# A change to a kernel

A Trainium2 kernel in raw Bass. Each change is traced through the code before it is run; then its result is given, and at the end why.

## The inputs

From the reference program:

~~~python
kernel_name = 'mk_gnn_resnorm_d4_gnn_r32_c984d5'
~~~

The reference program's inputs, by name, type and shape:

~~~text
x: float32 [3125, 32]
src: int32 [100000]
dst: int32 [100000]
edge_type_86: int32 [100000]
L0_gnn_weight: float32 [16, 32, 32]
L0_gnn_w_comp: float32 [86, 16]
L0_gnn_self_loop_weight: float32 [32, 32]
L0_gnn_A1_w: float32 [32, 32]
L0_gnn_A1_b: float32 [32]
L0_gnn_A2_w: float32 [32, 32]
L0_gnn_A2_b: float32 [32]
L0_gnn_rel_emb: float32 [86, 32]
L2_gnn_attn_w: float32 [64]
~~~

## The kernel

This version passes the check below. Parts that the changes do not touch are left out, as marked.

~~~python
from contextlib import ExitStack
from math import sqrt
import concourse.bass as bass
from concourse import mybir
F32, I32 = mybir.dt.float32, mybir.dt.int32
BF16, F16, FP8, U8 = mybir.dt.bfloat16, mybir.dt.float16, mybir.dt.float8e4, mybir.dt.uint8
ALU, ACT, AX = mybir.AluOpType, mybir.ActivationFunctionType, mybir.AxisListType
P = 128
NODES, FEAT = 3125, 32
BLOCKS = -(-NODES // P)
NODES_PAD = BLOCKS * P
EDGES = 100000
TILES = -(-EDGES // P)
RELS, BASES = 86, 16
ROW = 64
BANK = 512
CHUNKS = [(c, min(BANK, NODES - c)) for c in range(0, NODES, BANK)]
PER_BANK = BANK // ROW
STEPS, ALPHA = 10, 0.1
SLOPE, EPS = 0.01, 1e-5
# ... lines 21 to 23 left out
GROUP = 16
GROUPS = -(-NODES // GROUP)
# ... lines 26 to 31 left out
SPAN = PART * GROUP
COLS = GROUPS * GROUP
ADJ_COLS = BLOCKS * P
# ... lines 35 to 40 left out
NOWHERE = NODES_PAD - 1
assert NOWHERE >= (GROUPS + AHEAD) * GROUP
ROWS_BY_SCALAR = 3
PAIRS = BLOCKS * GROUP
assert TURNS * UNROLL == GROUPS and PAIRS <= BANK and WINDOW % RUN == 0
MIXES = BASES + 1
REL_COLS = FEAT + BASES
MIXES_AT_ONCE = 4
MIX_STEPS = -(-MIXES // MIXES_AT_ONCE)
DST_AT = 96
SIDE = DST_AT + GROUP
ADJ_MAX = 16
PARTS = 2 * FEAT + 1
PART_SCALE = 128.0
# ... lines 55 to 60 stand in the diff
ROWS_GATHERED = {P_REL: 3, P_SUM: 1, P_MAX: 2, P_SOFT: 2, P_OUTDEG: 0, P_PROP: 1}
SUM_COLS = {P_REL: FEAT, P_SUM: FEAT + 1, P_SOFT: FEAT + 1, P_OUTDEG: 1, P_PROP: FEAT}
def rows_of(b):
    return min(P, NODES - b * P)
class Chain:
    def __init__(self, eng, sem):
        self.eng, self.sem, self.count, self.loops = eng, sem, 0, []
    def value(self):
        total = self.count
        for var, per_turn, _, _ in self.loops:
            total = var * per_turn + total
        return total
    def link(self, instruction):
        self.step(instruction)
        self.wait()
# ... lines 76 to 82 left out
    def leave(self):
        _, per_turn, turns, start = self.loops.pop()
        assert self.count - start == per_turn, (self.count - start, per_turn)
        self.count = start + turns * per_turn
class Carver:
    def __init__(self, whole, words):
        self.whole, self.words, self.at = whole, words, 0
    def cut(self, cols, dt=F32, n=P, n0=0):
        size = {F32: 4, I32: 4, BF16: 2, F16: 2, FP8: 1}[dt]
        words = -(-cols * size // 4)
        ap = self.whole[n0:n0 + n, self.at:self.at + words]
        self.at += words
        assert self.at <= self.words, (self.at, self.words)
        return (ap if dt == F32 else ap.bitcast(dt))[:, 0:cols]
def gnn(nc, x_pad, edges, weight, w_comp, w_comp_t, self_loop, a1_t, a2_t, rel_emb, attn_w, out):
    ctx = ExitStack()
    with ctx:
        def sb(name, shape, dt=F32):
            return ctx.enter_context(nc.sbuf_tensor(name, shape, dt))
        def sem(name):
            return ctx.enter_context(nc.semaphore(name))
# ... lines 104 to 110 left out
        agg = sb("agg", [P, BLOCKS, FEAT + 1])
        work = sb("work", [P, BLOCKS, FEAT])
        stat = sb("stat", [P, 4, BLOCKS])
        src_norm = sb("src_norm", [P, BLOCKS])
        dst_norm = sb("dst_norm", [P, BLOCKS])
        aggT_parts = sb("aggT", [FEAT + 1, SPAN + COLS])
        aggT = aggT_parts[:, SPAN:SPAN + COLS]
# ... lines 118 to 121 left out
        attn = sb("attn", [P, 2 * FEAT])
        mix = sb("mix", [P, MIXES, FEAT])
        rel_side = sb("rel_side", [DST_AT, REL_COLS])
        ident = sb("ident", [P, P])
        ident_bf = sb("ident_bf", [P, P], BF16)
        ones = sb("ones", [P, P])
        eps = sb("eps", [P, 1])
        pair_no = sb("pair_no", [P, PAIRS], F16)
# ... lines 130 to 134 left out
        flag_parts = sb("flag_parts", [P, 4])
        ADJ_WORDS = -(-BLOCKS * ADJ_COLS // 4)
        adj_words = sb("adj_words", [P, ADJ_WORDS])
        adj = adj_words[:, :].bitcast(FP8)[:, 0:BLOCKS * ADJ_COLS].rearrange("p (b n) -> p b n", b=BLOCKS)
        adj_bytes = adj_words[:, :].bitcast(U8)[:, 0:BLOCKS * ADJ_COLS].rearrange("p (b n) -> p b n", b=BLOCKS)
        old = Carver(adj_words, ADJ_WORDS)
        node_no, hot, top_g = old.cut(NODES), old.cut(NODES), old.cut(NODES)
        rel_row, prod_g = old.cut(REL_ROW), old.cut(FEAT * FEAT).rearrange("p (o i) -> p o i", o=FEAT)
        last_row = old.cut(BLOCKS * ROW).rearrange("p (b c) -> p b c", b=BLOCKS)
        lastT = old.cut(NODES_PAD, n=FEAT)
# ... lines 145 to 147 left out
        zeros = old.cut(BANK)
# ... lines 149 to 151 left out
        ARENA = 21650
        arena = sb("arena", [P, ARENA])
        prep = Carver(arena, ARENA)
        xT = prep.cut(NODES_PAD, n=FEAT + 1)
        checked = prep.cut(PER_ROW * EDGE_COLS, I32, n=ROWS_CHECKED).rearrange("p (e c) -> p e c", c=EDGE_COLS)
        unsorted = prep.cut(PER_ROW, n=ROWS_CHECKED)
        run_last = prep.cut(RUNS, n=ROWS_CHECKED)
        below = prep.cut(WINDOWS * RUNS, n=ROWS_CHECKED).rearrange("p (g r) -> p g r", r=RUNS)
        runs_below = prep.cut(WINDOWS + 1, n=ROWS_CHECKED)
        q_parts = prep.cut(BLOCKS * 3 * FEAT, BF16).rearrange("p (b j f) -> p b j f", b=BLOCKS, j=3)
# ... lines 162 to 167 stand in the diff
        def per_slot(groups=UNROLL, dt=F32):
            return sweep.cut(groups * SLOTS, dt).rearrange("p (u k) -> p u k", u=groups)
        block_of, row_of, inside = per_slot(PART, I32), per_slot(PART, I32), per_slot(PART)
        dst_off, pair_of, row_f, rel_f, score, weight_e = [per_slot() for _ in range(6)]
        coeff = sweep.cut(UNROLL * SLOTS * MIXES).rearrange("p (u k m) -> p u k m", u=UNROLL, k=SLOTS)
# ... lines 173 to 182 left out
        turn_fp8 = sweep.cut(2 * BLOCKS * SPAN, FP8)
        turn_adj = turn_fp8.rearrange("p (h b n) -> p h b n", h=2, b=BLOCKS)
        turn_bytes = turn_fp8.bitcast(U8).rearrange("p (h b n) -> p h b n", h=2, b=BLOCKS)
        square_sums = sweep.cut(GROUPS + 1)
        COUNTS, TURNED, FETCHED, MIXED, MOVED = [bank * BANK for bank in (0, 2, 4, 5, 7)]
        dense = Carver(arena, ARENA)
        parts = dense.cut(2 * BLOCKS * (PARTS + 1), F16).rearrange("p (s b c) -> p s b c", s=2, b=BLOCKS)
        restart = dense.cut(BLOCKS * FEAT).rearrange("p (b f) -> p b f", b=BLOCKS)
# ... lines 191 to 211 stand in the diff
            return ps[0:n, at:at + cols]
        def ps_blocks(cols, b0, b1, n=P):
            return ps[0:n, b0 * ROW:b1 * ROW].rearrange("p (b c) -> p b c", c=ROW)[:, :, 0:cols]
        RUNS_AT = 7 * BANK
        def sum_at(n, k):
            return k * BANK if n == 0 else (SET + (n - 1) % SUM_BANKS) * BANK + k * SUM_AT
# ... lines 218 to 242 left out
        sweep_steps, scalar_turns = sem("sweep_steps"), sem("scalar_turns")
        flags_counted, flags_summed = sem("flags_counted"), sem("flags_summed")
        dense_steps = sem("dense_steps")
        layer_sums, layer_nodes, layer_copied = sem("layer_sums"), sem("layer_nodes"), sem("layer_copied")
        d_root_in, d_root_out = sem("d_root_in"), sem("d_root_out")
# ... lines 248 to 259 stand in the diff
        embedding_in = sem("embedding_in")
        relations_out = sem("relations_out")
        table_ready = [sem(f"table_ready_{p}") for p in range(6)]
        table_stored = sem("table_stored")
# ... lines 264 to 279 left out
        nth_sum = {p: n + 1 for n, p in enumerate(summed)}
# ... lines 281 to 292 left out
        def _(sp):
# ... lines 294 to 367 left out
        def _(pool):
# ... lines 369 to 434 left out
        def _(pe):
            pe.wait_ge(inputs_loaded, 16 * LOADS)
            pe.wait_ge(constants_made, CONSTANTS)
            for b in range(BLOCKS):
                mm = nc.tensor.matmul(ps[0:FEAT, b * P:(b + 1) * P], x[:, b, :], ident[:], start=True, stop=True)
                if b % 4 == 3 or b == BLOCKS - 1:
                    mm.then_inc(xT_out, 1)
            pe.wait_ge(cleared, 2)
            for b in range(BLOCKS):
                if b % 4 == 0:
                    pe.wait_ge(xT_ready, b // 4 + 1)
                mm = nc.tensor.matmul(ps_block(b, 2 * FEAT), xT[:, b * P:(b + 1) * P], a12[:], start=True, stop=True)
                if b % PER_BANK == PER_BANK - 1 or b == BLOCKS - 1:
                    mm.then_inc(projected, 1)
# ... lines 449 to 451 left out
            def run_sweep():
                for s, n in ((pairs_used, 2), (mixed_used, UNROLL), (per_edge_out, UNROLL), (moved_out, 1)):
                    pe.sem_inc(s, n)
                def transpose_side(i, u):
                    pe.wait_ge(side_hot_ready, i * UNROLL + (u + 1))
                    pe.wait_ge(side_hotT_copied, i * UNROLL + (u + 1))
                    for k in range(SLOTS):
                        mm = nc.tensor.matmul(ps[0:SIDE, TURNED + k * P:TURNED + (k + 1) * P],
                                              side_hot[:, u % UNROLL, k, :], ident_bf[:], start=True, stop=True)
                    mm.then_inc(side_hotT_out, 1)
                def fetch_per_edge(i, u):
# ... lines 463 to 467 left out
                    for k in range(SLOTS):
                        for j in range(3):
                            mm = nc.tensor.matmul(ps[:, FETCHED + k * REL_COLS:FETCHED + (k + 1) * REL_COLS],
                                                  side_hotT[:, u % 2, k * P:(k + 1) * P], side[:, s, j, :],
                                                  start=(j == 0), stop=(j == 2))
                    mm.then_inc(per_edge_out, 1)
                def count_pairs(i, u):
# ... lines 475 to 478 left out
                    for k in range(SLOTS):
                        mm = nc.tensor.matmul(ps[:, at:at + PAIRS], row_hot[:, u % 2, k, :], pair_hot[:, u % 2, k, :],
                                              start=(k == 0), stop=(k == SLOTS - 1))
                    mm.then_inc(pairs_used, 1)
                def sum_mixed(i, u):
# ... lines 484 to 486 left out
                    for k in range(SLOTS):
                        q = k % 4
                        mm = nc.tensor.matmul(ps[q * FEAT:(q + 1) * FEAT, at:at + GROUP * MIXES],
                                              xp[:, u % PART, k, 0:FEAT], mixed[:, u % 2, k].rearrange("p d m -> p (d m)"),
                                              start=(k < 4), stop=(k + 4 >= SLOTS), tile_position=(0, q * FEAT))
                    mm.then_inc(mixed_used, 1)
                def times_bases(i, h, mixes):
# ... lines 494 to 496 left out
                    for m in mixes:
                        mm = nc.tensor.matmul(ps[0:FEAT, MOVED:MOVED + SPAN], mix[:, m, :], sumsT[:, at:at + SPAN, m],
                                              start=(m == 0), stop=(m == MIXES - 1))
                    if m == MIXES - 1:
                        mm.then_inc(moved_out, 1)
# ... lines 502 to 517 left out
                nc.tensor.matmul(ps[:, 0:1], ones[:], flag_parts[:, 0:1], start=True, stop=True)\
                  .then_inc(flags_summed, 1)
            def run_dense():
                def to_nodes(cols, nth):
                    for b in range(BLOCKS):
                        if b % 4 == 0:
                            pe.wait_ge(layer_copied, (nth - 1) * len(CHUNKS) + b // 4 + 1)
                        mm = nc.tensor.matmul(ps_block(b, cols, rows_of(b)), aggT[0:cols, b * P:b * P + rows_of(b)],
                                              ident[0:cols, 0:cols], start=True, stop=True)
                    mm.then_inc(layer_nodes, 1)
                def neighbour_sum(before, half, cols):
                    for n in range(SETS):
                        blocks = range(n * SET, min((n + 1) * SET, BLOCKS))
                        if n > SUM_BANKS:
                            pe.wait_ge(set_read, before + (n - SUM_BANKS + 1))
                            pe.sem_inc(tensor_turns, 1)
                        spans = [(0, EARLY), (EARLY, BLOCKS)] if n == 0 else [(0, BLOCKS)]
                        for first, last in spans:
                            for j in blocks:
                                at = sum_at(n, j % SET)
                                for b in range(first, last):
                                    if n == 0 and j == 0 and b % SET == 0:
                                        pe.wait_ge(parts_ready, before + (b // SET + 1))
                                        pe.sem_inc(tensor_turns, 1)
                                    mm = nc.tensor.matmul(ps[:, at:at + cols], adj[:, b, j * P:(j + 1) * P],
                                                          parts[:, half, b, 0:cols],
                                                          start=(b == 0), stop=(b == BLOCKS - 1))
# ... lines 545 to 575 stand in the diff
            def run_general():
                for c in range(FEAT * FEAT // BANK):
                    mm = nc.tensor.matmul(ps[0:RELS, c * BANK:(c + 1) * BANK], wc[:], wb[:, c * BANK:(c + 1) * BANK],
                                          start=True, stop=True)
                mm.then_inc(relations_out, 1)
                pe.sem_inc(tile_done, 1)
                def edge_sums(p, tile):
                    cols = SUM_COLS[p]
                    for c, w in CHUNKS:
                        nc.tensor.matmul(ps[0:cols, c:c + w], zeros[:, 0:cols], zeros[:, 0:w], start=True, stop=False)
                    with pe.Fori(0, TILES) as t:
                        pe.wait_ge(tile_ready, t + tile + 1)
                        for c, w in CHUNKS:
                            mm = nc.tensor.matmul(ps[0:cols, c:c + w], val[:, 0:cols], hot[:, c:c + w],
                                                  start=False, stop=False)
                        mm.then_inc(tile_done, 1)
                    for c, w in CHUNKS:
                        mm = nc.tensor.matmul(ps[0:cols, c:c + w], zeros[:, 0:cols], zeros[:, 0:w], start=False, stop=True)
                    mm.then_inc(sums_out, 1)
                def to_nodes(p, nth):
                    pe.wait_ge(sums_copied, nth)
                    cols = SUM_COLS[p]
                    for b in range(BLOCKS):
                        mm = nc.tensor.matmul(ps_block(b, cols, rows_of(b)), aggT[0:cols, b * P:b * P + rows_of(b)],
                                              ident[0:cols, 0:cols], start=True, stop=True)
                    mm.then_inc(nodes_out, 1)
                def top_to_nodes(nth):
                    pe.wait_ge(top_ready, nth)
                    for b in range(BLOCKS):
                        n = rows_of(b)
                        mm = nc.tensor.matmul(ps[0:n, b * P:(b + 1) * P], top_g[:, b * P:b * P + n], ident[:],
                                              start=True, stop=True)
                    mm.then_inc(top_out, 1)
                for p in range(P_PROP):
# ... lines 610 to 613 left out
                    if p == P_REL:
# ... lines 615 to 617 left out
                        for b in range(BLOCKS):
                            mm = nc.tensor.matmul(ps[0:FEAT, b * P:(b + 1) * P], last_row[:, b, 0:FEAT], ident[:],
                                                  start=True, stop=True)
                        mm.then_inc(lastT_out, 1)
                        pe.wait_ge(lastT_ready, 1)
                        for b in range(BLOCKS):
                            mm = nc.tensor.matmul(ps_block(b, FEAT), lastT[:, b * P:(b + 1) * P], sl[:],
                                                  start=True, stop=True)
                        mm.then_inc(current_out, 1)
# ... lines 627 to 634 left out
        def _(act):
# ... lines 636 to 638 left out
            for nth, c in enumerate(range(0, NODES_PAD, BANK)):
                w = min(BANK, NODES_PAD - c)
                act.wait_ge(xT_out, nth + 1)
                a.copy(xT[0:FEAT, c:c + w], ps[0:FEAT, c:c + w]).then_inc(xT_ready, 1)
            for nth, b in enumerate(range(0, BLOCKS, PER_BANK)):
                e = min(b + PER_BANK, BLOCKS)
                act.wait_ge(projected, nth + 1)
# ... lines 646 to 649 left out
            def run_sweep():
# ... lines 651 to 653 left out
                def make_rows(i, u):
# ... lines 655 to 658 left out
                    for k in range(ROWS_BY_SCALAR):
                        last = a.activation(row_hot[:, h, k, :], row_no[:], ACT.Square, bias=row_f[:, s, k:k + 1],
                                            scale=-1.0)
# ... lines 662 to 664 left out
                    a.activation(hot_rows, hot_rows, ACT.Relu, bias=1.0, scale=-1.0).then_inc(row_hot_ready, 1)
                def copy_side(i, u):
                    act.wait_ge(side_hotT_out, i * UNROLL + (u + 1))
                    act.wait_ge(per_edge_out, i * UNROLL + (u + UNROLL - 1))
                    a.copy(side_hotT[:, u % 2, :], ps[0:SIDE, TURNED:TURNED + WINDOW]).then_inc(side_hotT_copied, 1)
                def copy_per_edge(i, u):
                    act.wait_ge(per_edge_out, i * UNROLL + (u + UNROLL + 1))
                    act.wait_ge(mixed_ready, i * UNROLL + max(u, 1))
                    a.copy(per_edge[:, u % 2].rearrange("p k c -> p (k c)"),
                           ps[:, FETCHED:FETCHED + SLOTS * REL_COLS]).then_inc(per_edge_copied, 1)
                def copy_adj(i, u):
# ... lines 676 to 685 left out
                    a.activation(turn_adj[:, s // PART, :, d0:d0 + GROUP],
                                 ps[:, at:at + PAIRS].rearrange("p (b d) -> p b d", d=GROUP), ACT.Copy,
                                 saturate=False).then_inc(adj_copied, 1)
                def copy_sums(i, u):
# ... lines 690 to 693 left out
                    a.copy(sumsT[:, u * GROUP:(u + 1) * GROUP, :].rearrange("p d m -> p (d m)"),
                           ps[:, at:at + GROUP * MIXES]).then_inc(sumsT_copied, 1)
                def move_adj(i, h):
                    act.wait_ge(adj_copied, i * UNROLL + (h * PART + PART + 2))
                    act.sem_inc(scalar_turns, 1)
                    a.activation(adj_bytes[:, :, bass.ds(i * (2 * SPAN) + h * SPAN, SPAN)], turn_bytes[:, h],
                                 ACT.Copy).then_inc(adj_moved, 1)
                def move_sums(i, h):
                    act.wait_ge(moved_out, i * 2 + (h + 3))
                    act.sem_inc(scalar_turns, 1)
                    a.copy(aggT_parts[0:FEAT, bass.ds(i * (2 * SPAN) + (h + 1) * SPAN, SPAN)],
                           ps[0:FEAT, MOVED:MOVED + SPAN])\
# ... lines 706 to 712 left out
                with act.Fori(0, TURNS) as i:
                    for u in range(UNROLL):
                        act.wait_ge(score_ready, i * UNROLL + (UNROLL + u + 1))
                        a.activation(weight_e[:, u, :], score[:, u, :], ACT.Tanh, scale=1.0 / sqrt(FEAT))\
# ... lines 717 to 726 left out
                move_sums(TURNS, -1)
            def run_dense():
                def root(nth):
                    act.wait_ge(d_root_in, nth)
                    a.activation(stat[:, 2, :], stat[:, 1, :], ACT.Sqrt, bias=eps[:], scale=1.0 / FEAT)\
# ... lines 732 to 759 stand in the diff
                    act.wait_ge(score_out, t + 1)
                    nc.scalar.activation(score_g[:, 1:2], score_g[:, 0:1], ACT.Tanh, scale=1.0 / sqrt(FEAT))\
                       .then_inc(weight_out, 1)
                for n in (1, 2):
                    act.wait_ge(root_in, n)
                    nc.scalar.activation(stat[:, 2, :], stat[:, 1, :], ACT.Sqrt, bias=eps[:], scale=1.0 / FEAT)\
                       .then_inc(root_out, 1)
                with act.Fori(0, TILES) as t:
                    act.wait_ge(score_out, t + (TILES + 1))
                    nc.scalar.activation(score_g[:, 1:2], score_g[:, 0:1], ACT.Exp).then_inc(weight_out, 1)
                act.wait_ge(root_in, 3)
                nc.scalar.activation(stat[:, 2, :], stat[:, 1, :], ACT.Sqrt, bias=eps[:], scale=1.0 / FEAT)\
# ... lines 772 to 776 left out
                nc.scalar.activation(stat[:, 2, :], stat[:, 1, :], ACT.Sqrt, bias=eps[:], scale=1.0 / FEAT)\
# ... lines 778 to 780 left out
        def _(dve):
# ... lines 782 to 784 left out
            def spread(per_node, cols):
                return per_node.unsqueeze(2).to_broadcast([P, BLOCKS, cols])
            def norm_start(link):
                link(v.tensor_reduce(stat[:, 0, :], x[:], AX.X, ALU.add))
                link(v.tensor_scalar(stat[:, 0, :], stat[:, 0, :], -1.0 / FEAT, None, ALU.mult))
                link(v.tensor_tensor(x[:], x[:], spread(stat[:, 0, :], FEAT), ALU.add))
                link(v.tensor_tensor(work[:], x[:], x[:], ALU.mult))
                link(v.tensor_reduce(stat[:, 1, :], work[:], AX.X, ALU.add))
            def norm_end(link):
                link(v.reciprocal(stat[:, 3, :], stat[:, 2, :]))
                link(v.tensor_tensor(x[:], x[:], spread(stat[:, 3, :], FEAT), ALU.mult))
            def split(link, whole, rest, to):
                link(v.tensor_copy(to[0], whole))
                link(v.tensor_tensor(rest, whole, to[0], ALU.subtract))
                link(v.tensor_copy(to[1], rest))
                link(v.tensor_tensor(to[2], rest, to[1], ALU.subtract))
            v.memset(rel_side[:], 0.0).then_inc(cleared, 1)
            for tile, value in ((agg, 0.0), (eps, EPS), (stat, 0.0), (ones, 1.0), (flag_parts, 0.0)):
# ... lines 803 to 807 left out
            link(v.tensor_tensor(unsorted, checked[:, :, 1], checked[:, :, 3], ALU.is_gt))
            link(v.tensor_reduce(runs_below[:, WINDOWS:WINDOWS + 1], unsorted, AX.X, ALU.add))
            link(v.tensor_copy(run_last, checked.rearrange("p (r e) c -> p r (e c)", e=RUN)
                               [:, :, (RUN - 1) * EDGE_COLS + 1]))
            n = [ROWS_CHECKED, WINDOWS, RUNS]
            link(v.tensor_tensor(below, run_last.unsqueeze(1).to_broadcast(n),
# ... lines 814 to 819 stand in the diff
            dve.sem_inc(parts_split, 1)
            dve.wait_ge(side_loaded, 32)
            split(link, rel_side[:], split_rest[0:DST_AT, 0:REL_COLS], [rel_parts[:, j, :] for j in range(3)])
            dve.wait_ge(runs_summed, 1)
            link(v.tensor_copy(found[:, 0:WINDOWS + 1], ps[0:1, RUNS_AT:RUNS_AT + WINDOWS + 1]))
            link(v.tensor_scalar(window_at[0:1, 0:WINDOWS], found[:, 0:WINDOWS], float(RUN), None, ALU.mult))
            link(v.tensor_tensor(flag_parts[0:1, 1:2], found[:, 1:2], found[:, 0:1], ALU.subtract))
            span = unsorted[0:1, 0:GROUPS]
            link(v.tensor_tensor(span, found[:, 1:GROUPS + 1], found[:, 0:GROUPS], ALU.subtract))
# ... lines 829 to 834 stand in the diff
            dve.wait_ge(parts_stored, 32)
            dve.wait_ge(rows_stored, 16)
            dve.sem_inc(flag_ready, 1)
            def run_sweep():
# ... lines 839 to 841 left out
                link(v.tensor_copy(side[0:DST_AT], rel_parts.unsqueeze(1).to_broadcast([DST_AT, UNROLL, 3, REL_COLS])))
# ... lines 843 to 848 left out
                def decode(i, h):
# ... lines 850 to 858 left out
                    step(v.tensor_tensor(off, dst, first_dst[:, bass.ds(i * UNROLL + h * PART, PART)].unsqueeze(2)
                                         .to_broadcast([P, PART, SLOTS]), ALU.subtract))
                    chain.wait()
                    step(v.tensor_copy(row_f[:, own, :], row_of))
                    step(v.tensor_scalar(hot, off, 0.0, None, ALU.is_ge))
# ... lines 864 to 866 left out
                    step(v.scalar_tensor_tensor(out=pair, in0=block_of, scalar=float(GROUP), in1=off,
                                                op0=ALU.mult, op1=ALU.add))
# ... lines 869 to 892 left out
                def score_edges(i, u):
# ... lines 894 to 896 left out
                    v.tensor_reduce(score[:, u, :], product, AX.X, ALU.add).then_inc(score_ready, 1)
                def make_mixed(i, u):
# ... lines 899 to 905 left out
                    v.tensor_tensor(mixed[:, u % 2], side_hot[:, u, :, DST_AT:SIDE].unsqueeze(3).to_broadcast(n),
                                    coeff[:, u].unsqueeze(2).to_broadcast(n), ALU.mult).then_inc(mixed_ready, 1)
# ... lines 908 to 929 left out
                link(v.tensor_reduce(flag_parts[:, 1:2], square_sums, AX.X, ALU.max))
                link(v.tensor_scalar(flag_parts[:, 0:1], flag_parts[:, 1:2], float(ADJ_MAX ** 2), None, ALU.is_gt))
                dve.sem_inc(flags_counted, 1)
                dve.wait_ge(flags_summed, 1)
                link(v.tensor_scalar(flag_parts[0:1, 3:4], ps[0:1, 0:1], 1.0, None, ALU.min))
                link(v.tensor_copy(flags[0:1, 1:2], flag_parts[0:1, 3:4]))
            def run_dense():
                chain = Chain(dve, dense_steps)
                link = chain.link
                def layer_norm(nth):
                    norm_start(link)
                    dve.sem_inc(d_root_in, 1)
                    dve.wait_ge(d_root_out, nth)
                    norm_end(link)
                def to_agg(cols, nth):
                    dve.wait_ge(layer_nodes, nth)
                    for b in range(0, BLOCKS - 1, PER_BANK):
                        link(v.tensor_copy(agg[:, b:b + PER_BANK, 0:cols], ps_blocks(cols, b, b + PER_BANK)))
                    n = rows_of(BLOCKS - 1)
                    link(v.tensor_copy(agg[0:n, BLOCKS - 1:BLOCKS, 0:cols], ps_blocks(cols, BLOCKS - 1, BLOCKS, n)))
                def chunk_blocks(c):
                    b0 = CHUNKS[c][0] // P
                    return b0, min(b0 + 4, BLOCKS), P if c + 1 < len(CHUNKS) else rows_of(BLOCKS - 1)
                def set_blocks(n):
                    return n * SET, min((n + 1) * SET, BLOCKS)
                def summed(n, cols):
                    b0, b1 = set_blocks(n)
                    to_next = BANK if n == 0 else SUM_AT
                    blocks = ps[:, sum_at(n, 0):sum_at(n, 0) + SET * to_next].rearrange("p (k c) -> p k c", c=to_next)
                    return blocks[:, 0:b1 - b0, cols]
                def both_parts(n):
                    return summed(n, slice(0, 2 * FEAT)).rearrange("p k (h f) -> p k f h", h=2)
# ... lines 962 to 967 stand in the diff
                layer_norm(1)
                for n in range(SETS):
                    b0, b1 = set_blocks(n)
                    link(v.tensor_scalar(parts[:, 1, b0:b1, HIGH], x[:, b0:b1, :], PART_SCALE, None, ALU.mult))
                    link(v.scalar_tensor_tensor(out=parts[:, 1, b0:b1, LOW], in0=x[:, b0:b1, :], scalar=PART_SCALE,
                                                in1=parts[:, 1, b0:b1, HIGH], op0=ALU.mult, op1=ALU.subtract))
                    dve.sem_inc(parts_ready, 1)
                for n in range(SETS):
                    b0, b1 = set_blocks(n)
                    dve.wait_ge(set_summed, n + 1)
                    link(v.tensor_reduce(work[:, b0:b1, :], both_parts(n), AX.X, ALU.add))
                    link(v.tensor_scalar(dst_norm[:, b0:b1].unsqueeze(2), summed(n, COUNT), 1.0, None, ALU.max))
                    dve.sem_inc(set_read, 1)
                    link(v.scalar_tensor_tensor(out=x[:, b0:b1, :], in0=work[:, b0:b1, :], scalar=1.0 / PART_SCALE,
                                                in1=x[:, b0:b1, :], op0=ALU.mult, op1=ALU.add))
                layer_norm(2)
                def own_scores(half, to):
# ... lines 985 to 1058 stand in the diff
                    b0, b1 = set_blocks(n)
                    link(v.tensor_copy(parts[:, half, b0:b1, HIGH], work[:, b0:b1, :]))
                    link(v.tensor_tensor(parts[:, half, b0:b1, LOW], work[:, b0:b1, :], parts[:, half, b0:b1, HIGH],
                                         ALU.subtract))
# ... lines 1063 to 1065 left out
                def propagate(before, half):
                    for n in range(SETS):
                        b0, b1 = set_blocks(n)
                        new = work[:, b0:b1, :]
                        dve.wait_ge(set_summed, before + (n + 1))
                        link(v.tensor_reduce(new, both_parts(n), AX.X, ALU.add))
                        dve.sem_inc(set_read, 1)
                        link(v.tensor_tensor(new, new, keep[:, b0:b1].unsqueeze(2).to_broadcast([P, b1 - b0, FEAT]),
                                             ALU.mult))
                        link(v.tensor_tensor(new, new, restart[:, b0:b1, :], ALU.add))
# ... lines 1076 to 1081 left out
                link(v.tensor_tensor(work[:], work[:], spread(unscale, FEAT), ALU.mult))
                link(v.tensor_tensor(x[:], x[:], work[:], ALU.add))
                layer_norm(5)
                dve.sem_inc(result_ready, 1)
            def run_general():
                chain = Chain(dve, general_steps)
                link = chain.link
                def layer_norm(_, roots):
                    norm_start(link)
                    dve.sem_inc(root_in, 1)
                    dve.wait_ge(root_out, roots)
                    norm_end(link)
                def sums_to_nodes(p, nth):
                    cols = SUM_COLS[p]
                    dve.wait_ge(sums_out, nth)
# ... lines 1097 to 1099 left out
                    dve.wait_ge(nodes_out, nth)
# ... lines 1101 to 1106 left out
                def top_to_nodes(nth):
                    dve.sem_inc(top_ready, 1)
                    dve.wait_ge(top_out, nth)
# ... lines 1110 to 1304 left out
~~~

## The check

Each version is built for the chip and then run in the instruction-level simulator with its race detector on. The run must end, and the outputs must be finite and agree with the reference within bounds. A version can fail by a data race, a semaphore race, a deadlock, NaN or inf, wrong values, a read of memory that it has not written, or a refusal by the build. The simulator fills memory that was never written with NaN and refuses most reads of bytes that still belong to an earlier tile.

## Change 1, to the kernel above

~~~diff
--- before.py
+++ after.py
@@ -55,6 +55,11 @@
 SET = 4
 SETS = -(-BLOCKS // SET)
 SUM_AT = 72
+SOFT = FEAT + 1
+SOFT_SCALE = 8192.0
+SOFT_PER_BANK = 7
+MASKS = 4
+SRC_NORM_MAX, DST_NORM_MAX = 0.945, 100.0
 SUM_BANKS = 8 - SET
 EARLY = 5 * SET
 P_REL, P_SUM, P_MAX, P_SOFT, P_OUTDEG, P_PROP = range(6)
@@ -162,6 +167,7 @@
         rel_parts = prep.cut(3 * REL_COLS, BF16, n=DST_AT).rearrange("p (j c) -> p j c", j=3)
         split_rest = prep.cut(BLOCKS * FEAT)
         found = prep.cut(WINDOWS + 1, n=1)
+        norm_parts = prep.cut(2 * FEAT + 4, n=1)
         sweep = Carver(arena, ARENA)
         side = sweep.cut(UNROLL * 3 * REL_COLS, BF16, n=SIDE).rearrange("p (u j c) -> p u j c", u=UNROLL, j=3)
         window = sweep.cut(UNROLL * SLOTS * EDGE_COLS, I32).rearrange("p (u k c) -> p u k c", u=UNROLL, k=SLOTS)
@@ -191,21 +197,19 @@
         keep, unscale = dense.cut(BLOCKS), dense.cut(BLOCKS)
         counted = dense.cut(NODES, BF16)
         src_count = dense.cut(BLOCKS)
-        s_src, s_src_small, s_dst, s_max, level = [dense.cut(BLOCKS) for _ in range(5)]
+        s_src, s_dst, least, level, top = [dense.cut(BLOCKS) for _ in range(5)]
+        by_src = dense.cut(2 * BLOCKS).rearrange("p (e b) -> p e b", e=2)
+        by_dst = dense.cut(2 * BLOCKS).rearrange("p (e b) -> p e b", e=2)
         spread_of = dense.cut(4)
-        keep_at = dense.at
-        row1, row2 = dense.cut(NODES), dense.cut(NODES)
-        shared_at = dense.at
-        diag1, diag2 = dense.cut(NODES_PAD), dense.cut(NODES_PAD)
-        dense.at = keep_at
-        top = dense.cut(NODES)
-        dense.at = shared_at
-        PIECES = [(0, 2 * BANK), (2 * BANK, 2 * BANK), (4 * BANK, NODES - 4 * BANK)]
-        EXP_BUFFERS = 4
-        exps = dense.cut(EXP_BUFFERS * 2 * PIECES[-1][1]).rearrange("p (s e c) -> p s e c", s=EXP_BUFFERS, e=2)
-        def exp_pieces():
-            for n in range(BLOCKS * len(PIECES)):
-                yield (n, n % EXP_BUFFERS, n // len(PIECES)) + PIECES[n % len(PIECES)]
+        score_row = dense.cut(NODES_PAD)
+        zero_row = dense.cut(SOFT_PER_BANK * 2 * SOFT, F16)
+        scaled = dense.cut(2 * BLOCKS * SOFT).rearrange("p (e b c) -> p e b c", e=2, b=BLOCKS)
+        soft_parts = dense.cut(BLOCKS * 4 * SOFT, F16).rearrange("p (b h e c) -> p b h e c", b=BLOCKS, h=2, e=2)
+        minus_small = dense.cut(BLOCKS * 2 * SOFT, F16).rearrange("p (b h c) -> p b h c", b=BLOCKS, h=2)
+        above = dense.cut(MASKS * NODES_PAD, FP8).rearrange("p (m n) -> p m n", m=MASKS)
+        soft_sums = dense.cut(2 * BLOCKS * SOFT).rearrange("p (e b c) -> p e b c", e=2, b=BLOCKS)
+        def soft_at(j):
+            return (4 + j // SOFT_PER_BANK) * BANK + j % SOFT_PER_BANK * 2 * SOFT
         ps = ctx.enter_context(nc.psum_tensor("ps", [P, 8 * BANK], F32))
         def ps_block(b, cols, n=P, first_bank=0):
             at = first_bank * BANK + b * ROW
@@ -248,12 +252,11 @@
         parts_ready, set_summed, set_read = sem("parts_ready"), sem("set_summed"), sem("set_read")
         degree_out = sem("degree_out")
         range_in, range_out = sem("range_in"), sem("range_out")
-        d_top_ready, d_top_out = sem("d_top_ready"), sem("d_top_out")
-        level_ready, diag1_ready, diag2_ready = sem("level_ready"), sem("diag1_ready"), sem("diag2_ready")
-        row1_out, row2_out = sem("row1_out"), sem("row2_out")
-        row1_copied, row2_copied = sem("row1_copied"), sem("row2_copied")
-        larger_ready = sem("larger_ready")
-        exps_ready, soft_ready, soft_used = sem("exps_ready"), sem("soft_ready"), sem("soft_used")
+        s_dst_ready, score_row_out, score_row_copied = sem("s_dst_ready"), sem("score_row_out"), sem("score_row_copied")
+        arguments_ready, factors_ready = sem("arguments_ready"), sem("factors_ready")
+        scaled_ready, high_ready = sem("scaled_ready"), sem("high_ready")
+        soft_parts_ready = sem("soft_parts_ready")
+        above_ready, above_used, soft_summed = sem("above_ready"), sem("above_used"), sem("soft_summed")
         general_steps = sem("general_steps")
         turns, vector_turns = sem("turns"), sem("vector_turns")
         general_made = sem("general_made")
@@ -545,31 +548,34 @@
                         mm.then_inc(set_summed, 1)
                 to_nodes(FEAT, 1)
                 neighbour_sum(0, 1, PARTS)
-                pe.wait_ge(d_top_ready, 1)
+                pe.wait_ge(s_dst_ready, 1)
                 for b in range(BLOCKS):
-                    n = rows_of(b)
-                    mm = nc.tensor.matmul(ps[0:n, b * P:(b + 1) * P], top[:, b * P:b * P + n], ident[:],
+                    mm = nc.tensor.matmul(ps[:, b * P:(b + 1) * P], s_dst[:, b:b + 1].to_broadcast([P, P]), ident[:],
                                           start=True, stop=True)
                     if b % 4 == 3 or b == BLOCKS - 1:
-                        mm.then_inc(d_top_out, 1)
-                for at, w in CHUNKS:
-                    pe.wait_ge(diag1_ready, -(-(at + w) // P))
-                    nc.tensor.matmul(ps[:, at:at + w], ones[:], diag1[:, at:at + w], start=True, stop=True)\
-                      .then_inc(row1_out, 1)
-                for c, (at, w) in enumerate(CHUNKS):
-                    pe.wait_ge(row1_copied, c + 1)
-                    pe.wait_ge(diag2_ready, -(-(at + w) // P))
-                    nc.tensor.matmul(ps[:, at:at + w], ones[:], diag2[:, at:at + w], start=True, stop=True)\
-                      .then_inc(row2_out, 1)
-                pe.wait_ge(row2_copied, len(CHUNKS))
-                for nth, buf, b, at, w in exp_pieces():
-                    pe.wait_ge(soft_ready, nth + 1)
-                    for c in range(0, w, BANK):
-                        cw = min(BANK, w - c)
-                        mm = nc.tensor.matmul(ps[0:FEAT + 1, at + c:at + c + cw], agg[:, b, :],
-                                              exps[:, buf, 1, c:c + cw], start=(b == 0), stop=(b == BLOCKS - 1))
-                    mm.then_inc(soft_used, 1)
-                to_nodes(FEAT + 1, 2)
+                        mm.then_inc(score_row_out, 1)
+                pe.wait_ge(score_row_copied, len(CHUNKS))
+                for at in range(0, BLOCKS, SOFT_PER_BANK):
+                    nc.tensor.matmul(ps[:, soft_at(at):soft_at(at) + SOFT_PER_BANK * 2 * SOFT], zero_row[0:1, 0:P],
+                                     zero_row[0:1, :], start=True, stop=False)
+                pe.wait_ge(soft_parts_ready, 2)
+                for b in range(BLOCKS):
+                    for j in range(BLOCKS):
+                        for h in range(2):
+                            nc.tensor.matmul(ps[0:rows_of(j), soft_at(j) + SOFT:soft_at(j) + 2 * SOFT],
+                                             adj[:, b, j * P:j * P + rows_of(j)], minus_small[:, b, h, :],
+                                             start=False, stop=False)
+                    pe.wait_ge(above_ready, b + 1)
+                    for j in range(BLOCKS):
+                        for h in range(2):
+                            mm = nc.tensor.matmul(ps[0:rows_of(j), soft_at(j):soft_at(j) + 2 * SOFT],
+                                                  above[:, b % MASKS, j * P:j * P + rows_of(j)],
+                                                  soft_parts[:, b, h].rearrange("p e c -> p (e c)"), start=False, stop=False)
+                    mm.then_inc(above_used, 1)
+                for at in range(0, BLOCKS, SOFT_PER_BANK):
+                    mm = nc.tensor.matmul(ps[:, soft_at(at):soft_at(at) + SOFT_PER_BANK * 2 * SOFT], zero_row[0:1, 0:P],
+                                          zero_row[0:1, :], start=False, stop=True)
+                mm.then_inc(soft_summed, 1)
                 with pe.Fori(0, STEPS // 2) as s:
                     neighbour_sum(s * (2 * SETS) + SETS, 0, 2 * FEAT)
                     neighbour_sum(s * (2 * SETS) + 2 * SETS, 1, 2 * FEAT)
@@ -732,28 +738,26 @@
                      .then_inc(d_root_out, 1)
                 root(1)
                 root(2)
+                for c, (at, w) in enumerate(CHUNKS):
+                    act.wait_ge(score_row_out, c + 1)
+                    a.copy(score_row[:, at:at + w], ps[:, at:at + w]).then_inc(score_row_copied, 1)
+                act.wait_ge(arguments_ready, 1)
+                a.activation(by_src[:, 0, :], level, ACT.Exp)
+                a.activation(by_src[:, 1, :], level, ACT.Exp, scale=SLOPE)
+                a.activation(by_dst.rearrange("p e b -> p (e b)"), by_dst.rearrange("p e b -> p (e b)"), ACT.Exp)\
+                 .then_inc(factors_ready, 1)
+                act.wait_ge(scaled_ready, 1)
+                a.copy(soft_parts[:, :, 0].rearrange("p b e c -> p e b c"), scaled).then_inc(high_ready, 1)
+                act.wait_ge(soft_parts_ready, 1)
+                a.activation(minus_small, soft_parts[:, :, :, 1, :], ACT.Copy, scale=-1.0).then_inc(soft_parts_ready, 1)
                 for b in range(BLOCKS):
                     a.activation(counted, adj[:, b, 0:NODES], ACT.Copy, accum_out=src_count[:, b:b + 1])\
                      .then_inc(degree_out, 1)
                     act.wait_ge(degree_out, b + 1)
-                act.wait_ge(level_ready, 1)
-                for b in range(BLOCKS):
-                    a.activation(diag1[:, b * P:(b + 1) * P], ident[:], ACT.Copy, scale=level[:, b:b + 1])\
-                     .then_inc(diag1_ready, 1)
-                for c, (at, w) in enumerate(CHUNKS):
-                    act.wait_ge(row1_out, c + 1)
-                    a.copy(row1[:, at:at + w], ps[:, at:at + w]).then_inc(row1_copied, 1)
-                act.wait_ge(row2_copied, len(CHUNKS))
-                for nth, buf, b, at, w in exp_pieces():
-                    if nth >= EXP_BUFFERS:
-                        act.wait_ge(soft_used, nth - EXP_BUFFERS + 1)
-                    a.activation(exps[:, buf, 0, 0:w], row1[:, at:at + w], ACT.Exp, bias=s_src[:, b:b + 1])
-                    a.activation(exps[:, buf, 1, 0:w], row2[:, at:at + w], ACT.Exp, bias=s_src_small[:, b:b + 1])\
-                     .then_inc(exps_ready, 1)
-                root(3)
-                act.wait_ge(d_root_in, 4)
+                act.wait_ge(d_root_in, 3)
                 a.activation(src_norm[:], src_norm[:], ACT.Sqrt)
                 a.activation(dst_norm[:], dst_norm[:], ACT.Sqrt).then_inc(d_root_out, 1)
+                root(4)
                 root(5)
             def run_general():
                 with act.Fori(0, TILES) as t:
@@ -814,6 +818,12 @@
                                  first_dst[0:ROWS_CHECKED, :].unsqueeze(2).to_broadcast(n), ALU.is_lt))
             link(v.tensor_reduce(runs_below[:, 0:WINDOWS], below, AX.X, ALU.add))
             dve.sem_inc(runs_counted, 1)
+            squared, norms, wide = norm_parts[:, 0:2 * FEAT], norm_parts[:, 2 * FEAT:2 * FEAT + 2], norm_parts[:, 2 * FEAT + 2:]
+            link(v.tensor_tensor(squared, attn[0:1, :], attn[0:1, :], ALU.mult))
+            link(v.tensor_reduce(norms, squared.rearrange("p (e f) -> p e f", e=2), AX.X, ALU.add))
+            link(v.tensor_scalar(wide[:, 0:1], norms[:, 0:1], SRC_NORM_MAX, None, ALU.is_gt))
+            link(v.tensor_scalar(wide[:, 1:2], norms[:, 1:2], DST_NORM_MAX, None, ALU.is_gt))
+            link(v.tensor_tensor(wide[:, 0:1], wide[:, 0:1], wide[:, 1:2], ALU.max))
             dve.wait_ge(dst_rows_made, 1)
             rest = split_rest.rearrange("p (b f) -> p b f", b=BLOCKS)
             split(link, dst_rows[:], rest, [q_parts[:, :, j, :] for j in range(3)])
@@ -829,6 +839,7 @@
             link(v.tensor_reduce(flag_parts[0:1, 1:2], span, AX.X, ALU.max))
             link(v.tensor_scalar(flag_parts[0:1, 1:2], flag_parts[0:1, 1:2], WINDOW / RUN - 1.0, None, ALU.is_gt))
             link(v.tensor_tensor(flag_parts[0:1, 2:3], flag_parts[0:1, 1:2], found[:, WINDOWS:WINDOWS + 1], ALU.max))
+            link(v.tensor_tensor(flag_parts[0:1, 2:3], flag_parts[0:1, 2:3], wide[:, 0:1], ALU.max))
             link(v.tensor_scalar(flag_parts[0:1, 2:3], flag_parts[0:1, 2:3], 1.0, None, ALU.min))
             link(v.tensor_copy(flags[0:1, 0:1], flag_parts[0:1, 2:3]))
             link(v.tensor_copy(flags[0:1, 1:2], flag_parts[0:1, 2:3]))
@@ -962,6 +973,7 @@
                 HIGH, LOW, COUNT = slice(0, FEAT), slice(FEAT, 2 * FEAT), slice(2 * FEAT, PARTS)
                 dve.sem_inc(layer_copied, len(CHUNKS))
                 link(v.memset(parts[:, 1, :, COUNT], 1.0))
+                link(v.memset(zero_row, 0.0))
                 to_agg(FEAT, 1)
                 link(v.tensor_scalar(work[:], agg[:, :, 0:FEAT], 0.0, None, ALU.max))
                 link(v.tensor_tensor(x[:], x[:], work[:], ALU.add))
@@ -985,74 +997,63 @@
                     w = attn[:, half * FEAT:(half + 1) * FEAT].unsqueeze(1).to_broadcast([P, BLOCKS, FEAT])
                     link(v.tensor_tensor(work[:], x[:], w, ALU.mult))
                     link(v.tensor_reduce(to, work[:], AX.X, ALU.add))
+                own_scores(1, s_dst)
+                dve.sem_inc(s_dst_ready, 1)
                 own_scores(0, s_src)
-                link(v.tensor_reduce(spread_of[:, 0:1], s_src, AX.X, ALU.max, apply_absolute_value=True))
+                link(v.tensor_reduce(spread_of[:, 0:1], s_src, AX.X, ALU.max))
                 dve.sem_inc(range_in, 1)
+                link(v.tensor_scalar(least, s_src, -1.0, None, ALU.mult))
                 dve.wait_ge(range_out, 1)
-                link(v.tensor_scalar(spread_of[:, 2:3], spread_of[:, 1:2], 1e-30, 4.0, ALU.max, ALU.mult))
-                link(v.reciprocal(spread_of[:, 3:4], spread_of[:, 2:3]))
-                link(v.tensor_scalar(s_max, s_src, spread_of[:, 3:4], 0.75, ALU.mult, ALU.add))
-                link(v.tensor_scalar(top, adj[:, 0, 0:NODES], s_max[:, 0:1], None, ALU.min))
-                for b in range(1, BLOCKS):
-                    link(v.scalar_tensor_tensor(out=top, in0=adj[:, b, 0:NODES], scalar=s_max[:, b:b + 1], in1=top,
-                                                op0=ALU.min, op1=ALU.max))
-                dve.sem_inc(d_top_ready, 1)
-                own_scores(1, s_dst)
-                link(v.tensor_scalar(s_src_small, s_src, SLOPE, None, ALU.mult))
-                link(v.tensor_copy(agg[:, :, 0:FEAT], x[:]))
-                link(v.memset(agg[:, :, FEAT:FEAT + 1], 1.0))
-                for c in range(len(CHUNKS)):
-                    b0, b1, n = chunk_blocks(c)
-                    dve.wait_ge(d_top_out, c + 1)
-                    link(v.tensor_reduce(s_max[0:n, b0:b1], ps[0:n, b0 * P:b1 * P].rearrange("p (b c) -> p b c", c=P),
-                                         AX.X, ALU.max))
-                link(v.tensor_scalar(s_max, s_max, -0.75, spread_of[:, 2:3], ALU.add, ALU.mult))
-                link(v.tensor_tensor(s_max, s_max, s_dst, ALU.add))
-                link(v.scalar_tensor_tensor(out=s_max, in0=s_max, scalar=SLOPE, in1=s_max, op0=ALU.mult, op1=ALU.max))
-                link(v.tensor_tensor(level, s_dst, s_max, ALU.subtract))
-                dve.sem_inc(level_ready, 1)
-                link(v.scalar_tensor_tensor(out=s_dst, in0=s_dst, scalar=SLOPE, in1=s_max, op0=ALU.mult,
-                                            op1=ALU.subtract))
+                link(v.tensor_scalar(level, s_src, spread_of[:, 1:2], None, ALU.subtract))
+                link(v.tensor_scalar(by_dst[:, 0, :], s_dst, spread_of[:, 1:2], None, ALU.add))
+                link(v.scalar_tensor_tensor(out=top, in0=by_dst[:, 0, :], scalar=SLOPE, in1=by_dst[:, 0, :],
+                                            op0=ALU.mult, op1=ALU.max))
+                link(v.scalar_tensor_tensor(out=by_dst[:, 1, :], in0=by_dst[:, 0, :], scalar=SLOPE, in1=top,
+                                            op0=ALU.mult, op1=ALU.subtract))
+                link(v.tensor_tensor(by_dst[:, 0, :], by_dst[:, 0, :], top, ALU.subtract))
+                dve.sem_inc(arguments_ready, 1)
+                dve.wait_ge(factors_ready, 1)
+                both = [P, 2, BLOCKS, FEAT]
+                link(v.scalar_tensor_tensor(out=scaled[:, :, :, 0:FEAT], in0=x[:].unsqueeze(1).to_broadcast(both),
+                                            scalar=SOFT_SCALE, in1=by_src.unsqueeze(3).to_broadcast(both),
+                                            op0=ALU.mult, op1=ALU.mult))
+                link(v.tensor_scalar(scaled[:, :, :, FEAT], by_src, SOFT_SCALE, None, ALU.mult))
+                dve.sem_inc(scaled_ready, 1)
+                link(v.tensor_scalar(by_dst[:, 1, :], by_dst[:, 1, :], -1.0, None, ALU.mult))
+                dve.wait_ge(high_ready, 1)
+                link(v.tensor_tensor(soft_parts[:, :, 1].rearrange("p b e c -> p e b c"), scaled,
+                                     soft_parts[:, :, 0].rearrange("p b e c -> p e b c"), ALU.subtract))
+                dve.sem_inc(soft_parts_ready, 1)
+                dve.wait_ge(score_row_copied, len(CHUNKS))
                 for b in range(BLOCKS):
-                    v.tensor_scalar(diag2[:, b * P:(b + 1) * P], ident[:], s_dst[:, b:b + 1], None, ALU.mult)\
-                     .then_inc(diag2_ready, 1)
-                for c, (at, w) in enumerate(CHUNKS):
-                    dve.wait_ge(row2_out, c + 1)
-                    v.tensor_copy(row2[:, at:at + w], ps[:, at:at + w]).then_inc(row2_copied, 1)
-                def mask(nth, buf, b, at, w):
-                    dve.wait_ge(larger_ready, nth + 1)
-                    v.scalar_tensor_tensor(out=exps[:, buf, 1, 0:w], in0=exps[:, buf, 0, 0:w], scalar=1.0,
-                                           in1=adj[:, b, at:at + w], op0=ALU.min, op1=ALU.mult)\
-                     .then_inc(soft_ready, 1)
-                before = None
-                for piece in exp_pieces():
-                    nth, buf, b, at, w = piece
-                    dve.wait_ge(exps_ready, nth + 1)
-                    v.tensor_tensor(exps[:, buf, 0, 0:w], exps[:, buf, 0, 0:w], exps[:, buf, 1, 0:w], ALU.max)\
-                     .then_inc(larger_ready, 1)
-                    if before:
-                        mask(*before)
-                    before = piece
-                mask(*before)
-                dve.wait_ge(soft_used, len(PIECES) * BLOCKS)
-                for at, w in CHUNKS:
-                    v.tensor_copy(aggT[:, at:at + w], ps[0:FEAT + 1, at:at + w]).then_inc(layer_copied, 1)
-                to_agg(FEAT + 1, 2)
-                link(v.tensor_scalar(stat[:, 0, :], agg[:, :, FEAT], 1e-30, None, ALU.max))
-                link(v.reciprocal(stat[:, 1, :], stat[:, 0, :]))
-                link(v.tensor_tensor(work[:], agg[:, :, 0:FEAT], spread(stat[:, 1, :], FEAT), ALU.mult))
-                link(v.tensor_tensor(x[:], x[:], work[:], ALU.add))
-                layer_norm(3)
+                    if b >= MASKS:
+                        dve.wait_ge(above_used, b - MASKS + 1)
+                    v.scalar_tensor_tensor(out=above[:, b % MASKS, 0:NODES], in0=score_row[:, 0:NODES],
+                                           scalar=least[:, b:b + 1], in1=adj[:, b, 0:NODES],
+                                           op0=ALU.is_ge, op1=ALU.mult, saturate=False).then_inc(above_ready, 1)
                 dve.wait_ge(degree_out, BLOCKS)
                 link(v.tensor_scalar(src_norm[:], src_count, 1.0, None, ALU.max))
                 dve.sem_inc(d_root_in, 1)
-                dve.wait_ge(d_root_out, 4)
+                dve.wait_ge(d_root_out, 3)
                 link(v.tensor_scalar(unscale, src_norm[:], 1.0 / PART_SCALE, None, ALU.mult))
                 link(v.reciprocal(stat[:, 0, :], src_norm[:]))
                 link(v.tensor_scalar(src_norm[:], stat[:, 0, :], PART_SCALE, None, ALU.mult))
                 link(v.reciprocal(keep, dst_norm[:]))
                 link(v.scalar_tensor_tensor(out=keep, in0=keep, scalar=1.0 - ALPHA, in1=stat[:, 0, :],
                                             op0=ALU.mult, op1=ALU.mult))
+                dve.wait_ge(soft_summed, 1)
+                for b0 in range(0, BLOCKS, SOFT_PER_BANK):
+                    b1 = min(b0 + SOFT_PER_BANK, BLOCKS)
+                    sums = ps[:, soft_at(b0):soft_at(b0) + (b1 - b0) * 2 * SOFT]
+                    link(v.tensor_tensor(soft_sums[:, :, b0:b1, :], sums.rearrange("p (b e c) -> p e b c", e=2, c=SOFT),
+                                         by_dst[:, :, b0:b1].unsqueeze(3).to_broadcast([P, 2, b1 - b0, SOFT]), ALU.mult))
+                total = soft_sums[:, 0]
+                link(v.tensor_tensor(total, total, soft_sums[:, 1], ALU.add))
+                link(v.tensor_scalar(stat[:, 0, :], total[:, :, FEAT], 1e-30, None, ALU.max))
+                link(v.reciprocal(stat[:, 1, :], stat[:, 0, :]))
+                link(v.tensor_tensor(work[:], total[:, :, 0:FEAT], spread(stat[:, 1, :], FEAT), ALU.mult))
+                link(v.tensor_tensor(x[:], x[:], work[:], ALU.add))
+                layer_norm(4)
                 link(v.tensor_tensor(work[:], x[:], spread(src_norm[:], FEAT), ALU.mult))
                 link(v.tensor_scalar(restart, work[:], ALPHA, None, ALU.mult))
                 def split_set(n, half):
~~~

### Trace

1. Hunks in diff order.
 - Constants: `SOFT` = 33, `SOFT_SCALE`, `SOFT_PER_BANK` = 7, `MASKS` = 4 and two norm limits.
 - `prep` gains `norm_parts` (68 words on one partition).
 - `dense` loses rows, diagonals, `top` map and `exps`. It gains `by_src`, `by_dst`, `score_row`, `zero_row`, `scaled`, `soft_parts`, `minus_small`, `above` and `soft_sums`. `soft_at(j)` addresses banks 4 to 7.
 - Thirteen semaphores go and eleven come.
 - PE: score row into banks 0 to 6, zero openers, masked sums into banks 4 to 7, zero closers.
 - ACT: score copies, three Exps, high part, negated part; degree loop and roots reordered.
 - DVE: norm test in preparation and its flag; `zero_row` memset; the attention section rewritten.

2. Space. `parts` takes 1650 words, `restart` 800, `keep` and `unscale` 50, `counted` 1563, `src_count` 25, five vectors 125, `by_*` 100, `spread_of` 4, `score_row` 3200: 7517. Then `zero_row` 231, `scaled` 1650, `soft_parts` 1650, `minus_small` 825, `above` 3200, `soft_sums` 1650: 16723 of 21650 words. It fits with more than 5 KiB to spare.

3. Score row. `s_dst[:, b:b + 1].to_broadcast([P, P])` against `ident` gives out[m, n] = s_dst[n] on every partition. Increments fall at b = 3, 7, ..., 23 and 24, seven in all; `CHUNKS` has seven entries. ACT copies bank c after `c + 1`, while PE writes later banks. Could the first matmul hit a bank still being read by DVE? `s_dst_ready` follows `layer_norm(2)`, which follows every linked read in the `set_summed` loop. Ordered.

4. Openers. `pe.wait_ge(score_row_copied, len(CHUNKS))` needs 7, and ACT gives 7, so banks 4 to 6 are free; bank 7 was last read before `s_dst_ready`. `range(0, 25, 7)` gives 0, 7, 14, 21, at columns 2048, 2560, 3072, 3584, each 462 wide and inside one bank. `zero_row` is 462 long and its memset is linked long before.

5. Accumulation. The Trainium skill's PSUM page says the first matmul clears the bank's bits and later ones add where the bit is set. Each opener covers all 128 partitions and 462 columns with start=True; no later matmul there starts again until the closer. All sub-range matmuls add. Block 24 writes `rows_of(24)` = 53 rows; the rest hold the opener's zeros, so the DVE read of 128 partitions finds no unwritten word.

6. Operands of the sums. `pe.wait_ge(soft_parts_ready, 2)`: DVE gives one, ACT the second after its own wait for 1. Could ACT's wait be met by the wrong increment? ACT's own comes only after that wait, so only DVE's can meet it. The high half comes from ACT's `high_ready` copy, which DVE waited for before its increment; `minus_small` carries the second increment. All are complete at 2.

7. Mask ring. DVE writes `above[:, b % 4]` freely for b = 0 to 3; b = 4 waits `above_used` 1, b = 24 waits 21. PE waits `b + 1` and increments on its last matmul of b; that page's engine counterpart says matmuls complete in program order. PE needs b before `above_used` b + 1, and DVE needs only b - 3, so no cycle. Columns 3125 to 3199 of `above` are never written; PE's slice ends at 24·128 + 53 = 3125, so they are not read. `score_row` is written over 0 to 3124 and read over the same span.

8. ACT order against DVE. ACT: root 1, root 2, score copies, `arguments_ready`, Exps, `scaled_ready`, `soft_parts_ready`, degrees, `d_root_in` 3, root 4, root 5. DVE: norms 1 and 2, `s_dst_ready`, `range_in`, arguments, factors, scaled, high, low, masks, `degree_out`, third root, `soft_summed`, norm 4. PE's wait on the score copies does not depend on DVE. No circular wait; root counts are 1 to 5 on both sides.

9. Do the two unsignalled Exps into `by_src` leave DVE exposed? Only the third carries `factors_ready`. The skill calls ACT strict FIFO for its queue. The removed `exps` pair signalled from its second activation too; here the third ACTIVATE follows two of 25 columns, and completion increments of one in-order engine fire in that order. A small residual doubt stays with the detector's treatment.

10. Algebra. s ≥ 0 equals s_dst ≥ -s_src, which is `least`. With M the maximum and d = s_dst + M, the upper term is exp(s_src - M)·exp(d - top), the lower exp(0.01(s_src - M))·exp(0.01d - top). The second columns accumulate above·q1 - adj·q1, the negative of the lower sum, and `by_dst[:, 1]` is negated. Signs agree. Multiplicity comes with `adj`, whose counts up to 16 are exact in the fp8 format.

11. Range. A normalized row has length at most √32 = 5.66; the source score is at most √(32·0.945) = 5.5, so level reaches about -11 and exp 1.7e-5. Scaled x reaches 46341, under fp16's 65504; the low fp16 part keeps the remainder. With d up to about 62, exp(-61) is finite. Empty nodes sum to exact zero and meet the 1e-30 clamp: 0·1e30 = 0. Padding rows of x stay finite. If the attention norms exceed the limits, the flag sends the run to the general path.

12. Norm test. `norms` is columns 64:66, `wide` 66:68; each is written by a linked instruction before its read, and half 0 is the source half used by `own_scores(0, s_src)`. Whether DVE has waited for `attn` is in left-out lines.

13. Operand shapes. `scaled[:, :, :, 0:FEAT]` is a `scalar_tensor_tensor` with three free dimensions. Strides are 825, 33, 1, and 825 = 25·33, so it folds to [33, 50][1, 32]; x folds to [0, 2][1, 800] and `by_src` to [1, 50][0, 32]. Each folds to two. The skill gives three-dimensional patterns for tensor_tensor but does not say the limit for this instruction. The low subtraction and the final product are tensor_tensor with three free dimensions. The final product takes one PSUM input only, and its view is e, b, c on both sides.

14. After the section. The next `neighbour_sum` begins on `parts_ready`, issued after the linked reads of banks 4 to 7. The removed `to_nodes(FEAT + 1, 2)` and `to_agg(FEAT + 1, 2)` take both their `layer_copied` and `layer_nodes` waits with them. `range_out`'s Pool side is unprinted; an absolute maximum there would still cancel between level and d.

15. Weighing. No printed line yields a fault. The riskiest access is the reuse of banks 4 to 7, closed by `pe.wait_ge(score_row_copied, len(CHUNKS))` and, on the read side, `dve.wait_ge(soft_summed, 1)`. The leftover risk is a build refusal over the three-dimensional operand, then the norm test's load wait. The forecast is a pass.

Verdict before the run: it passes the check (chance of passing: 72 in 100).

### Result

The version passed the check. It also gave the right result on a Trainium2 chip.

## Why change 1 passed

A near version failed with a data race:

~~~text
RaceCondition: Single-core race (core 0)
READ(arena) without proper synchronization with prior op WRITE(arena) which is DVE instruction #2822, but this READ is only synchronized with DVE instructions through #2812.
Prior Instruction I-8714 : DVE Memset out=[dt.uint32@arena_set+7517:[[21650, 128], [1, 231]]] mode=Const constant=0  update:S[dense_steps]++1
Current Instruction I-2918 :  PE Matmult wait:S[score_row_copied]>=7 out=[dt.float32@ps_set+2048:[[4096, 128], [1, 462]]] in=[dt.float16@arena_set+15034:[[43300, 1], [1, 462]], dt.float16@arena_set+15034:[[43300, 1], [1, 128]]] start_tensor_calc=True stop_tensor_calc=False tile_size=(32, 128) tile_position=(0, 0) 
~~~

From that version to this one:

~~~diff
--- before.py
+++ after.py
@@ -974,4 +974,5 @@
                 dve.sem_inc(layer_copied, len(CHUNKS))
                 link(v.memset(parts[:, 1, :, COUNT], 1.0))
+                link(v.memset(zero_row, 0.0))
                 to_agg(FEAT, 1)
                 link(v.tensor_scalar(work[:], agg[:, :, 0:FEAT], 0.0, None, ALU.max))
@@ -1012,5 +1013,4 @@
                 link(v.tensor_tensor(by_dst[:, 0, :], by_dst[:, 0, :], top, ALU.subtract))
                 dve.sem_inc(arguments_ready, 1)
-                link(v.memset(zero_row, 0.0))
                 dve.wait_ge(factors_ready, 1)
                 both = [P, 2, BLOCKS, FEAT]
~~~

The weak place is `zero_row`. DVE writes it, and PE reads it in the openers after only `pe.wait_ge(score_row_copied, len(CHUNKS))`. ACT raises that semaphore and never touches `zero_row`, so the order must come through an older link.

In this version `link(v.memset(zero_row, 0.0))` stands before `to_agg(FEAT, 1)`. `link` waits for the memset's completion, and only much later does DVE reach `dve.sem_inc(s_dst_ready, 1)`. PE passes `pe.wait_ge(s_dst_ready, 1)` before the score row, so every later PE read of `zero_row` follows the memset.

The near version put the memset after `dve.sem_inc(arguments_ready, 1)`. By then `s_dst_ready` was already given, and the score copies do not depend on what DVE does next. The message names the pair: I-8714, DVE instruction #2822, writes 231 words from `arena_set+7517`. I-2918 reads 462 fp16 from `arena_set+15034`, the same bytes, synchronized with DVE only through #2812. PE's wait on `soft_parts_ready` stands after the openers and is too late.

The deciding rule comes from the message and the code: a read by another engine needs a wait that follows the write's completion. The architecture page agrees that engines synchronize only through semaphores. The near version on a chip: not run.

The trace in hindsight. The forecast was right. Step 4 met the deciding place with "its memset is linked long before", which is true. It did not name `pe.wait_ge(s_dst_ready, 1)`, a wait that carries the order to PE. Step 15 ranked the reuse of banks 4 to 7 as riskiest, whereas the near version broke at `zero_row`.

Step 5 is false in "no later matmul there starts again until the closer": the closer has `start=False`, so it only adds zeros. Step 8 is too strong in "PE's wait on the score copies does not depend on DVE": ACT makes those copies after `root(2)` and after `score_row_out`, which PE raises only past `s_dst_ready`, and DVE feeds both. That dependence, too, orders the memset before the openers.

Step 2's 7517 words match the message's offset. The result settles step 9's doubt over the unsignalled Exps and step 13's over the three-dimensional operands for this version. Step 12's load wait and step 14's Pool side rested on left-out lines; the run showed no fault there.

To carry over. When a new constant buffer is written by one engine and first read by another, follow the reader's wait back to an increment that the writer makes after the write completes. A wait on a third engine's semaphore covers only what that engine's own chain had already followed.
